# A change to a kernel

A Trainium2 kernel in Tile for eight cores. Each change is traced through the code before it is run; then its result is given, and at the end why.

## The inputs

From the reference program:

~~~python
kernel_name = 'mk_macaron_d1_jaxref_r8_aeec90'
_drawn_inputs = setup_float32
def setup_float32(seed: int=0):
    np.random.seed(seed)
    _w = jnp.asarray
    def _L0_attn_setup():
        import jax, jax.numpy as jnp
        import numpy as np
        B, L, D, P = (4, 512, 128, 32)
        EPS = 1e-08
        def _feature_map(x):
            return jax.nn.elu(x) + 1.0
        key = jax.random.key(0)
        kx, kq, kk, kv, kp = jax.random.split(key, 5)
        x = jax.random.normal(kx, (B, L, D), dtype=jnp.float32)
        scale = 1.0 / np.sqrt(D)
        Wq = jax.random.uniform(kq, (D, D), jnp.float32, -scale, scale)
        Wk = jax.random.uniform(kk, (D, D), jnp.float32, -scale, scale)
        Wv = jax.random.uniform(kv, (D, D), jnp.float32, -scale, scale)
        g = jax.random.normal(kp, (D, P), dtype=jnp.float32)
        proj, _ = jnp.linalg.qr(g, mode='reduced')
        return {'x': x, 'Wq': Wq, 'Wk': Wk, 'Wv': Wv, 'proj': proj}
    _L0_attn_in = _L0_attn_setup()
    def _L0_ffn_setup():
        import jax, jax.numpy as jnp
        import numpy as np
        D_MODEL = 128
        D_FF = 512
        N_EXPERTS = 4
        key = jax.random.key(0)
        ks = jax.random.split(key, 8)
        s_in = 1.0 / np.sqrt(D_MODEL)
        s_ff = 1.0 / np.sqrt(D_FF)
        x = jax.random.normal(ks[0], (4, 256, D_MODEL), dtype=jnp.float32)
        W1 = jax.random.uniform(ks[1], (N_EXPERTS, D_MODEL, D_FF), jnp.float32, -s_in, s_in)
        b1 = jax.random.uniform(ks[2], (N_EXPERTS, D_FF), jnp.float32, -s_in, s_in)
        W2 = jax.random.uniform(ks[3], (N_EXPERTS, D_FF, D_MODEL), jnp.float32, -s_ff, s_ff)
        b2 = jax.random.uniform(ks[4], (N_EXPERTS, D_MODEL), jnp.float32, -s_ff, s_ff)
        Wg = jax.random.uniform(ks[5], (D_MODEL, N_EXPERTS), jnp.float32, -s_in, s_in)
        bg = jax.random.uniform(ks[6], (N_EXPERTS,), jnp.float32, -s_in, s_in)
        return {'x': x, 'W1': W1, 'b1': b1, 'W2': W2, 'b2': b2, 'Wg': Wg, 'bg': bg}
    _L0_ffn_in = _L0_ffn_setup()
    _d = {'L0_attn_x': _L0_attn_in['x'], 'L0_attn_Wq': _L0_attn_in['Wq'], 'L0_attn_Wk': _L0_attn_in['Wk'], 'L0_attn_Wv': _L0_attn_in['Wv'], 'L0_attn_proj': _L0_attn_in['proj'], 'L0_ffn_W1': _L0_ffn_in['W1'], 'L0_ffn_b1': _L0_ffn_in['b1'], 'L0_ffn_W2': _L0_ffn_in['W2'], 'L0_ffn_b2': _L0_ffn_in['b2'], 'L0_ffn_Wg': _L0_ffn_in['Wg'], 'L0_ffn_bg': _L0_ffn_in['bg']}
    _x0 = _d['L0_attn_x']
    _d['L0_attn_x'] = jax.random.normal(jax.random.fold_in(jax.random.key(0), 1), (2, 2048, 128), dtype=_x0.dtype)
    del _x0
    return _d
def setup_float32(seed=0):
    import zlib
    import numpy as np
    out = dict(_drawn_inputs(seed))
    spreads = {}
    factors = {}
    for name, (base, spread) in spreads.items():
        noise = np.random.default_rng([zlib.crc32(name.encode()), seed]).standard_normal(out[name].shape)
        drawn = base * np.exp(spread * noise) if base else spread * noise
        out[name] = jnp.asarray(drawn.astype(out[name].dtype))
    for name, factor in factors.items():
        out[name] = (out[name] * factor).astype(out[name].dtype)
    return out
def setup_inputs():
    return {k: jnp.asarray(v).astype(jnp.bfloat16) for k, v in setup_float32(0).items()}
~~~

## The kernel

This version passes the check below.

~~~python
import numpy as np
import ml_dtypes
from concourse import bass, mybir
BF = mybir.dt.bfloat16
F32 = mybir.dt.float32
ALU = mybir.AluOpType
ACT = mybir.ActivationFunctionType
AX = mybir.AxisListType
PS = bass.MemoryType.PSUM
def input_shard_spec():
    return {"L0_attn_x": (None, ("core_a", "core_b", "hbm"), None)}
def _tables():
    ident = np.eye(128, dtype=np.float32)
    cen = np.eye(128, dtype=np.float32)
    cen[127, :] = -1.0
    cen[:, 127] = 0.0
    return np.concatenate([ident, cen], axis=1).astype(ml_dtypes.bfloat16)
def kernel(tc, ins, outs):
    nc = tc.nc
    out = outs[0]
    V, S, G, T = nc.vector, nc.scalar, nc.gpsimd, nc.tensor
    groups = [list(range(8))]
    with (
        tc.tile_pool(name="const", bufs=1) as cp,
        tc.tile_pool(name="work", bufs=2) as wp,
        tc.tile_pool(name="ps_h", bufs=2, space=PS) as ph,
        tc.tile_pool(name="ps_y", bufs=1, space=PS) as py,
    ):
        ybank = [py.tile([128, 512], F32, name=f"ybank{i}") for i in range(2)]
        mbank = [py.tile([128, 512], F32, name=f"mbank{i}") for i in range(2)]
        ctr = {"y": 0, "m": 0}
        def pmt(dt=F32):
            h = mbank[ctr["m"] % 2]
            ctr["m"] += 1
            return h[:] if dt == F32 else h[:].bitcast(BF)
        def yt():
            ctr["y"] += 1
            return ybank[ctr["y"] % 2][:, 0:256].rearrange("p (c d) -> p c d", c=2)
        tab_d = nc.inline_tensor(_tables(), name="tables")
        xin = cp.tile([128, 2, 2, 128], BF, name="xin")
        nc.sync.dma_start(out=xin[:], in_=ins["L0_attn_x"][:, :, :].rearrange("b (p c) d -> p b c d", c=2))
        tab = cp.tile([128, 256], BF, name="tab")
        nc.sync.dma_start(out=tab[:], in_=tab_d[:, :])
        ident, cen = tab[:, 0:128], tab[:, 128:256]
        w1 = [cp.tile([128, 2, 512], BF, name=f"w1_{i}") for i in range(2)]
        w1p = cp.tile([128, 4, 512], BF, name="w1p")
        for i in range(2):
            nc.sync.dma_start(out=w1[i][:], in_=ins["L0_ffn_W1"][2 * i : 2 * i + 2].rearrange("e d f -> d e f"))
        wsrc = cp.tile([128, 512], BF, name="wsrc")
        V.memset(wsrc[:], 0.0)
        actw = cp.tile([128, 8], F32, name="actw")
        S.activation(actw[:], wsrc[:, 0:8], ACT.Gelu)
        wgh = cp.tile([128, 2, 4], BF, name="wgh")
        V.memset(wgh[:], 0.0)
        xnT = [cp.tile([128, 256], BF, name=f"xnT{i}") for i in range(2)]
        for i in range(2):
            V.memset(xnT[i][:], 1.0)
        row0 = cp.tile([128, 128], BF, name="row0")
        V.memset(row0[:], 0.0)
        V.memset(row0[0:1], 1.0)
        b2r = cp.tile([128, 4, 128], BF, name="b2r")
        V.memset(b2r[:], 0.0)
        G.dma_start(out=w1p[127:128], in_=ins["L0_ffn_b1"][:, :].unsqueeze(0))
        wg = cp.tile([128, 4], BF, name="wg")
        nc.sync.dma_start(out=wg[:], in_=ins["L0_ffn_Wg"][:, :])
        nc.sync.dma_start(out=wgh[127:128, 0, :], in_=ins["L0_ffn_bg"][:].unsqueeze(0))
        w2 = [cp.tile([128, 2, 4, 128], BF, name=f"w2_{i}") for i in range(2)]
        nc.sync.dma_start(out=w2[0][:], in_=ins["L0_ffn_W2"][0:2].rearrange("e (p c) d -> p e c d", c=4))
        nc.sync.dma_start(out=b2r[0:1], in_=ins["L0_ffn_b2"][:, :].unsqueeze(0))
        nc.sync.dma_start(out=w2[1][:], in_=ins["L0_ffn_W2"][2:4].rearrange("e (p c) d -> p e c d", c=4))
        proj = cp.tile([128, 32], BF, name="proj")
        nc.sync.dma_start(out=proj[:], in_=ins["L0_attn_proj"][:, :])
        wqkv = cp.tile([128, 3, 128], BF, name="wqkv")
        for i, nm in enumerate(("Wk", "Wq", "Wv")):
            nc.sync.dma_start(out=wqkv[:, i], in_=ins["L0_attn_" + nm][:, :])
        mhalf = cp.tile([128, 2], F32, name="mhalf")
        G.memset(mhalf[:], -0.5)
        kfp = [cp.tile([128, 2, 128], BF, name=f"kfp{i}") for i in range(2)]
        for i in range(2):
            G.memset(kfp[i][:], 0.0)
        def warm(n, cols=512):
            p = ph.tile([128, 1024], F32, name="ph")
            for _ in range(n):
                T.matmul(p[:, 0:cols], lhsT=wsrc[:, 0:128], rhs=wsrc[:, 0:cols], start=True, stop=True)
        def stats(x):
            st = wp.tile([128, 2, 6], F32, name="st")
            mv = wp.tile([128, 2, 2], F32, name="mv")
            for c in range(2):
                V.bn_stats(st[:, c], x[:, c])
            for c in range(2):
                V.bn_aggr(mv[:, c], st[:, c])
            rs = wp.tile([128, 2], F32, name="rs")
            ve = wp.tile([128, 2], F32, name="ve")
            G.tensor_scalar(ve[:], mv[:, :, 1], 1e-5, None, ALU.add)
            G.tensor_tensor(rs[:], ve[:], mhalf[:], ALU.pow)
            return mv, rs
        def apply(x, mv, rs):
            xn = wp.tile([128, 2, 128], BF, name="xn")
            for c in range(2):
                V.tensor_scalar(xn[:, c], x[:, c], mv[:, c, 0:1], rs[:, c : c + 1], ALU.subtract, ALU.mult)
            return xn
        def transposed(xn):
            pt = pmt(BF)
            for c in range(2):
                T.transpose(pt[:, c * 128 : (c + 1) * 128], xn[:, c], ident)
            return pt[:, 0:256]
        def evac_xnT(b, pt):
            V.tensor_copy(xnT[b][0:127], pt[0:127])
        gs = {}
        def W1(b, e):
            hp = ph.tile([128, 1024], F32, name="ph")
            for fc in range(4):
                T.matmul(hp[:, fc * 256 : (fc + 1) * 256], lhsT=w1p[:, e, fc::4], rhs=xnT[b][:], start=True, stop=True)
            g = wp.tile([128, 4, 256], BF, name=f"g{e}")
            S.activation(g[:].rearrange("p a b -> p (a b)"), hp[:], ACT.Gelu)
            gs[b, e] = g
        def gate(b):
            xT = xnT[b]
            lg = pmt()
            for c in range(2):
                for k in range(2):
                    T.matmul(lg[:, c * 4 : c * 4 + 4], lhsT=xT[:, c * 128 : (c + 1) * 128], rhs=wgh[:, k], start=(k == 0), stop=(k == 1))
            lv = lg[:, 0:8].rearrange("p (c e) -> p c e", c=2)
            mx = wp.tile([128, 2], F32, name="mx")
            V.tensor_reduce(mx[:], lv, AX.X, ALU.max)
            m1 = wp.tile([128, 2, 4], F32, name="m1")
            V.tensor_tensor(m1[:], lv, mx[:].unsqueeze(2).broadcast_to([128, 2, 4]), ALU.is_ge)
            n = wp.tile([128, 2, 2], F32, name="n")
            G.tensor_scalar(n[:], m1[:, :, 1:3], -1.0, 1.0, ALU.mult, ALU.add)
            P = wp.tile([128, 2, 4], F32, name="P")
            G.memset(P[:, :, 0:1], 0.5)
            G.tensor_scalar(P[:, :, 1:2], m1[:, :, 0:1], -0.5, 0.5, ALU.mult, ALU.add)
            G.tensor_tensor(P[:, :, 2:3], P[:, :, 1:2], n[:, :, 0:1], ALU.mult)
            G.tensor_tensor(P[:, :, 3:4], P[:, :, 2:3], n[:, :, 1:2], ALU.mult)
            m = wp.tile([128, 2, 4], F32, name="m")
            G.tensor_tensor(m[:], m1[:], P[:], ALU.mult)
            return m
        def W2(b, e):
            yp = yt()
            g = gs[b, e]
            T.matmul(yp, lhsT=row0[:], rhs=b2r[:, e].unsqueeze(1).broadcast_to([128, 2, 128]), start=True, stop=False, skip_group_check=True)
            for c in range(2):
                for fc in range(4):
                    T.matmul(
                        yp[:, c],
                        lhsT=g[:, fc, c * 128 : (c + 1) * 128],
                        rhs=w2[e // 2][:, e % 2, fc],
                        start=False,
                        stop=(c == 1 and fc == 3),
                        skip_group_check=True,
                    )
            return yp
        def comb(yp, e, m, acc, y):
            for c in range(2):
                V.scalar_tensor_tensor(y[:, c], yp[:, c], m[:, c, e : e + 1], acc[:, c], ALU.mult, ALU.add)
        def subm(x, mv):
            xc = wp.tile([128, 2, 128], BF, name="xc")
            for c in range(2):
                V.tensor_scalar(xc[:, c], x[:, c], mv[:, c, 0:1], None, ALU.subtract)
            return xc
        def qkv(pt):
            xT = wp.tile([128, 256], BF, name="xTa")
            V.tensor_copy(xT[:], pt)
            pp = ph.tile([128, 1024], F32, name="ph")
            for c in range(2):
                T.matmul(pp[:, c * 64 : c * 64 + 64], lhsT=xT[:, c * 128 : (c + 1) * 128], rhs=wall[:, 0:64], start=True, stop=True)
            for c in range(2):
                T.matmul(pp[:, 512 + c * 128 : 640 + c * 128], lhsT=xT[:, c * 128 : (c + 1) * 128], rhs=wall[:, 64:192], start=True, stop=True)
            return pp
        def feat_h(pp, rs):
            hs = wp.tile([128, 2, 64], F32, name="hs")
            V.tensor_tensor(hs[:], pp[:, 0:128].rearrange("p (c k) -> p c k", c=2), rs[:].unsqueeze(2).broadcast_to([128, 2, 64]), ALU.mult)
            ek = wp.tile([128, 2, 64], F32, name="ek")
            S.activation(ek[:], hs[:], ACT.Exp)
            rl = wp.tile([128, 2, 64], F32, name="rl")
            V.tensor_scalar(rl[:], hs[:], 0.0, None, ALU.max)
            return ek, rl
        def feat_k(b, ek, rl):
            V.scalar_tensor_tensor(kfp[b][:, :, 0:32], ek[:, :, 0:32], 1.0, rl[:, :, 0:32], ALU.min, ALU.add)
        def vals(pp, rs):
            v = wp.tile([128, 2, 128], BF, name="v")
            for c in range(2):
                S.mul(v[:, c], pp[:, 512 + c * 128 : 640 + c * 128], rs[:, c : c + 1])
            return v
        def kvmm(b, v):
            kv = pmt()
            for c in range(2):
                T.matmul(kv[:, 0:128], lhsT=kfp[b][:, c], rhs=v[:, c], start=(c == 0), stop=(c == 1))
            return kv
        def kvsend(b, kv):
            kvs = wp.tile([32, 128], BF, name="kvs")
            V.tensor_copy(kvs[:], kv[0:32, 0:128])
            with tc.collective(replica_groups=groups, shared_outs=[every[b][:]], sems=1, stream=f"kv{b}") as cc:
                (recv,) = cc.sems
                inc = cc.remote_dma_broadcast_einops(every[b][:], kvs[:], remote_sem=recv, repeat="R (h p) f -> S (R p) h f", sizes={"h": 2})
                cc.wait_inc(recv, inc, acquire=[every[b][:]])
        def qfeat1(ek, rl):
            qf = wp.tile([128, 2, 32], F32, name="qf")
            V.scalar_tensor_tensor(qf[:], ek[:, :, 32:64], 1.0, rl[:, :, 32:64], ALU.min, ALU.add)
            return qf
        def qfeat2(qf):
            z = wp.tile([128, 2], F32, name="z")
            V.tensor_reduce(z[:], qf[:], AX.X, ALU.add)
            return z
        def qfeat3(z):
            V.tensor_scalar(z[:], z[:], 1e-8, None, ALU.add)
            V.reciprocal(z[:], z[:])
        def qfeat4(qf, z):
            qz = wp.tile([128, 2, 32], BF, name="qz")
            V.tensor_tensor(qz[:], qf[:], z[:].unsqueeze(2).broadcast_to([128, 2, 32]), ALU.mult)
            qr = wp.tile([128, 4, 8, 16], BF, name="qr")
            V.tensor_copy(qr[:], qz[:].rearrange("p c (h k) -> p (c h) k", h=2).unsqueeze(2).broadcast_to([128, 4, 8, 16]))
            return qr
        def qtrans(qz):
            qT = wp.tile([128, 4, 128], BF, name="qT")
            pt = pmt(BF)
            for c in range(2):
                for h in range(2):
                    i = 2 * c + h
                    T.transpose(
                        pt[:, i * 128 : i * 128 + 128],
                        qz[:, i].rearrange("p r k -> p (r k)"),
                        ident,
                    )
            S.copy(qT[:].rearrange("p a b -> p (a b)"), pt[:, 0:512])
            return qT
        def attn_num(b, qT):
            nm = pmt()
            for c in range(2):
                for h in range(2):
                    T.matmul(nm[:, c * 128 : c * 128 + 128], lhsT=qT[:, 2 * c + h], rhs=every[b][:, h], start=(h == 0), stop=(h == 1))
            return nm[:, 0:256]
        def attn_add(nm, x, y):
            V.tensor_tensor(y[:].rearrange("p a b -> p (a b)"), nm, x[:].rearrange("p a b -> p (a b)"), ALU.add)
        def send_out(b):
            with tc.collective(replica_groups=groups, shared_outs=[gat[b][:]], sems=1, stream=f"out{b}") as cc:
                (recv,) = cc.sems
                inc = cc.remote_dma_broadcast_einops(gat[b][:], x3[b][:].rearrange("p c d -> p (c d)"), remote_sem=recv, repeat="R p f -> S p R f")
                cc.wait_inc(recv, inc, acquire=[gat[b][:]])
            nc.sync.dma_start(out=out[b].rearrange("(r p c) d -> p r (c d)", r=8, c=2), in_=gat[b][:])
        x1 = [cp.tile([128, 2, 128], F32, name=f"x1_{b}") for b in range(2)]
        x2 = [cp.tile([128, 2, 128], F32, name=f"x2_{b}") for b in range(2)]
        x3 = [cp.tile([128, 2, 128], BF, name=f"x3_{b}") for b in range(2)]
        every = [cp.tile([128, 2, 128], BF, name=f"every{b}") for b in range(2)]
        gat = [cp.tile([128, 8, 256], BF, name=f"gat{b}") for b in range(2)]
        wall = cp.tile([128, 192], BF, name="wall")
        def center(i):
            pw = ph.tile([128, 1024], F32, name="ph")
            for k in range(2):
                T.matmul(pw[:, k * 512 : k * 512 + 512], lhsT=cen, rhs=w1[i][:, k], start=True, stop=True)
            return pw
        def fill(n):
            for _ in range(n):
                T.matmul(ybank[0][:, 256:512], lhsT=wsrc[:, 0:128], rhs=wsrc[:, 0:256], start=True, stop=True)
        def body():
            warm(6)
            mv0, rs0 = stats(xin[:, 0])
            mv1, rs1 = stats(xin[:, 1])
            pw = center(0)
            for k in range(2):
                S.copy(w1p[0:127, k], pw[0:127, k * 512 : k * 512 + 512])
            xn0 = apply(xin[:, 0], mv0, rs0)
            pw = center(1)
            S.copy(w1p[0:127, 2], pw[0:127, 0:512])
            pt0 = transposed(xn0)
            evac_xnT(0, pt0)
            V.tensor_copy(w1p[0:127, 3], pw[0:127, 512:1024])
            xn1 = apply(xin[:, 1], mv1, rs1)
            W1(0, 0)
            pg = pmt()
            T.matmul(pg[:, 0:4], lhsT=cen, rhs=wg[:], start=True, stop=True)
            V.tensor_copy(wgh[0:127, 0], pg[0:127, 0:4])
            V.tensor_tensor(wgh[0:127, 1], pg[0:127, 0:4], wgh[0:127, 0], ALU.subtract)
            W1(0, 1)
            m0 = gate(0)
            pt1 = transposed(xn1)
            evac_xnT(1, pt1)
            W1(0, 2)
            y = W2(0, 0)
            comb(y, 0, m0, xin[:, 0], x1[0])
            m1 = gate(1)
            W1(0, 3)
            pq = pmt()
            for i in range(2):
                T.matmul(pq[:, i * 32 : i * 32 + 32], lhsT=wqkv[:, i], rhs=proj[:], start=True, stop=True)
            V.tensor_copy(wall[:, 0:64], pq[:, 0:64])
            pv = pmt(BF)
            T.transpose(pv[:, 0:128], wqkv[:, 2], ident)
            V.tensor_copy(wall[:, 64:192], pv[:, 0:128])
            y = W2(0, 1)
            comb(y, 1, m0, x1[0], x1[0])
            W1(1, 0)
            y = W2(0, 2)
            comb(y, 2, m0, x1[0], x1[0])
            W1(1, 1)
            y = W2(0, 3)
            comb(y, 3, m0, x1[0], x1[0])
            W1(1, 2)
            mv, rsA = stats(x1[0])
            xc = subm(x1[0], mv)
            y = W2(1, 0)
            W1(1, 3)
            pt = transposed(xc)
            comb(y, 0, m1, xin[:, 1], x1[1])
            y1 = W2(1, 1)
            pp = qkv(pt)
            comb(y1, 1, m1, x1[1], x1[1])
            ek, rl = feat_h(pp, rsA)
            v = vals(pp, rsA)
            y2 = W2(1, 2)
            y3 = W2(1, 3)
            feat_k(0, ek, rl)
            qf = qfeat1(ek, rl)
            comb(y2, 2, m1, x1[1], x1[1])
            z = qfeat2(qf)
            kv = kvmm(0, v)
            kvsend(0, kv)
            comb(y3, 3, m1, x1[1], x1[1])
            qfeat3(z)
            mv, rsB = stats(x1[1])
            qz = qfeat4(qf, z)
            xc = subm(x1[1], mv)
            fill(4)
            qT0 = qtrans(qz)
            fill(4)
            pt = transposed(xc)
            fill(2)
            pp = qkv(pt)
            fill(2)
            ek, rl = feat_h(pp, rsB)
            v = vals(pp, rsB)
            nm = attn_num(0, qT0)
            attn_add(nm, x1[0], x2[0])
            fill(4)
            feat_k(1, ek, rl)
            qf = qfeat1(ek, rl)
            mv, rsC = stats(x2[0])
            kv = kvmm(1, v)
            kvsend(1, kv)
            fill(6)
            z = qfeat2(qf)
            qfeat3(z)
            qz = qfeat4(qf, z)
            qT1 = qtrans(qz)
            xn = apply(x2[0], mv, rsC)
            fill(6)
            pt = transposed(xn)
            evac_xnT(0, pt)
            W1(0, 0)
            m0 = gate(0)
            W1(0, 1)
            nm = attn_num(1, qT1)
            attn_add(nm, x1[1], x2[1])
            mv, rsD = stats(x2[1])
            y = W2(0, 0)
            comb(y, 0, m0, x2[0], x2[0])
            W1(0, 2)
            xn = apply(x2[1], mv, rsD)
            y = W2(0, 1)
            pt = transposed(xn)
            evac_xnT(1, pt)
            comb(y, 1, m0, x2[0], x2[0])
            W1(0, 3)
            y = W2(0, 2)
            comb(y, 2, m0, x2[0], x2[0])
            W1(1, 0)
            y = W2(0, 3)
            m1 = gate(1)
            comb(y, 3, m0, x2[0], x3[0])
            W1(1, 1)
            y = W2(1, 0)
            send_out(0)
            comb(y, 0, m1, x2[1], x2[1])
            W1(1, 2)
            y = W2(1, 1)
            comb(y, 1, m1, x2[1], x2[1])
            W1(1, 3)
            y = W2(1, 2)
            comb(y, 2, m1, x2[1], x2[1])
            y = W2(1, 3)
            comb(y, 3, m1, x2[1], x3[1])
            send_out(1)
        E = mybir.EngineType
        with tc.manual_schedule(engines={E.PE, E.DVE, E.Activation, E.Pool}):
            body()
~~~

## The check

Each version is built for the chip and then run in the instruction-level simulator with its race detector on. The run must end, and the outputs must be finite and agree with the reference within bounds. A version can fail by a data race, a semaphore race, a deadlock, NaN or inf, wrong values, a read of memory that it has not written, or a refusal by the build. The simulator fills memory that was never written with NaN and refuses most reads of bytes that still belong to an earlier tile. Tile gives a tile its slot at its first write; tiles of one tag take their slots in the order in which the code first writes them, while other ready work may be reordered; a deadlock over slots is found when the kernel is built.

## Change 1, to the kernel above

~~~diff
--- before.py
+++ after.py
@@ -1,6 +1,7 @@
 import numpy as np
 import ml_dtypes
 from concourse import bass, mybir
+from concourse.libnrt import TRN2_NUM_CORES_PER_NODE, PhysicalAddress, get_dma_mask_from_physical, logical_to_physical_core_id
 BF = mybir.dt.bfloat16
 F32 = mybir.dt.float32
 ALU = mybir.AluOpType
@@ -77,7 +78,10 @@
         G.memset(mhalf[:], -0.5)
         kfp = [cp.tile([128, 2, 128], BF, name=f"kfp{i}") for i in range(2)]
         for i in range(2):
-            G.memset(kfp[i][:], 0.0)
+            V.memset(kfp[i][:], 0.0)
+        gat = [cp.tile([128, 8, 256], BF, name=f"gat{b}") for b in range(2)]
+        for b in range(2):
+            G.memset(gat[b][:], 0.0)
         def warm(n, cols=512):
             p = ph.tile([128, 1024], F32, name="ph")
             for _ in range(n):
@@ -190,10 +194,8 @@
         def kvsend(b, kv):
             kvs = wp.tile([32, 128], BF, name="kvs")
             V.tensor_copy(kvs[:], kv[0:32, 0:128])
-            with tc.collective(replica_groups=groups, shared_outs=[every[b][:]], sems=1, stream=f"kv{b}") as cc:
-                (recv,) = cc.sems
-                inc = cc.remote_dma_broadcast_einops(every[b][:], kvs[:], remote_sem=recv, repeat="R (h p) f -> S (R p) h f", sizes={"h": 2})
-                cc.wait_inc(recv, inc, acquire=[every[b][:]])
+            inc = cc.remote_dma_broadcast_einops(every[b][:], kvs[:], remote_sem=cc.sems[b], repeat="R (h p) f -> S (R p) h f", sizes={"h": 2})
+            cc.wait_inc(cc.sems[b], inc, acquire=[every[b][:]])
         def qfeat1(ek, rl):
             qf = wp.tile([128, 2, 32], F32, name="qf")
             V.scalar_tensor_tensor(qf[:], ek[:, :, 32:64], 1.0, rl[:, :, 32:64], ALU.min, ALU.add)
@@ -233,16 +235,23 @@
         def attn_add(nm, x, y):
             V.tensor_tensor(y[:].rearrange("p a b -> p (a b)"), nm, x[:].rearrange("p a b -> p (a b)"), ALU.add)
         def send_out(b):
-            with tc.collective(replica_groups=groups, shared_outs=[gat[b][:]], sems=1, stream=f"out{b}") as cc:
-                (recv,) = cc.sems
-                inc = cc.remote_dma_broadcast_einops(gat[b][:], x3[b][:].rearrange("p c d -> p (c d)"), remote_sem=recv, repeat="R p f -> S p R f")
-                cc.wait_inc(recv, inc, acquire=[gat[b][:]])
+            src = x3[b][:].rearrange("p c d -> p (c d)")
+            for arm in tc.SwitchCoreId([mybir.EngineType.Pool], n=narms):
+                rank = arm.logical % 8
+                ps = arm.pa.phys
+                pd = logical_to_physical_core_id(arm.logical - rank, arm.node_id_4, trn_type="TRN2")
+                pa = PhysicalAddress.from_phys(pd)
+                mask = get_dma_mask_from_physical(ps, pd)
+                cc.remote_dma(gat[b][:, rank], src, remote_sem=cc.sems[2 + b], pid=pa.pnc, routing_id=pa.rid, dma_engine_mask=mask)
+                if rank == 0:
+                    peers = [logical_to_physical_core_id(arm.logical + r, arm.node_id_4, trn_type="TRN2") for r in range(8)]
+                    total = sum(bin(get_dma_mask_from_physical(p, pd)).count("1") for p in peers)
+                    cc.wait_inc(cc.sems[2 + b], total, acquire=[gat[b][:]])
             nc.sync.dma_start(out=out[b].rearrange("(r p c) d -> p r (c d)", r=8, c=2), in_=gat[b][:])
         x1 = [cp.tile([128, 2, 128], F32, name=f"x1_{b}") for b in range(2)]
         x2 = [cp.tile([128, 2, 128], F32, name=f"x2_{b}") for b in range(2)]
         x3 = [cp.tile([128, 2, 128], BF, name=f"x3_{b}") for b in range(2)]
         every = [cp.tile([128, 2, 128], BF, name=f"every{b}") for b in range(2)]
-        gat = [cp.tile([128, 8, 256], BF, name=f"gat{b}") for b in range(2)]
         wall = cp.tile([128, 192], BF, name="wall")
         def center(i):
             pw = ph.tile([128, 1024], F32, name="ph")
@@ -381,5 +390,10 @@
             comb(y, 3, m1, x2[1], x3[1])
             send_out(1)
         E = mybir.EngineType
-        with tc.manual_schedule(engines={E.PE, E.DVE, E.Activation, E.Pool}):
+        narms = 4 * TRN2_NUM_CORES_PER_NODE
+        shared = [t[:] for t in (*every, *gat)]
+        with (
+            tc.manual_schedule(engines={E.PE, E.DVE, E.Activation, E.Pool}),
+            tc.collective(replica_groups=groups, shared_outs=shared, sems=4) as cc,
+        ):
             body()
~~~

### Trace

1. The hunks in order:
 - The import adds four names for core ids and DMA masks.
 - `kfp[i]` memsets move from `G` to `V`. `gat` (2 tiles, [128, 8, 256] bf16, 4096 bytes per partition each) moves up and gains `G.memset(gat[b][:], 0.0)`.
 - `kvsend` loses its own collective and uses `cc.sems[b]` on `every[b]`.
 - `send_out` replaces the broadcast by a switch on Pool: one `cc.remote_dma` per arm into `gat[b][:, rank]`, and a wait on `cc.sems[2 + b]` only where `rank == 0`. The later `gat` allocation is deleted.
 - The end defines `narms` and `shared`, and opens one collective with four semaphores around `body()`.

2. Names. `cc` and `narms` appear inside functions defined before them, but those functions run only from `body()`. By then both `narms = 4 * TRN2_NUM_CORES_PER_NODE` and `as cc` are bound. `every` and `gat` both exist before `shared` is formed. `gat` has one allocation before and after, so the space is unchanged. The names close.

3. `kfp`. The padding columns 32 to 127 of each half are read as weights in `kvmm`, and only columns 0:32 are rewritten by `feat_k`. The new `V.memset` covers the whole [128, 2, 128] tile in SBUF, a legal Vector write. It is traced before `feat_k(0)` and `kvmm(0)`, so the zero columns exist under the same name. The write to 0:32 is also on Vector, and the tracked overlap orders it.

4. Could Pool's memset of `gat` hit PSUM or reach an illegal operand? `gat` comes from `cp`, which is SBUF, and 2048 bf16 elements per partition are written. Legal. Its neighbours among the printed `G` calls are `G.memset(mhalf[:], -0.5)` before and the statistics work of `body()` after. They touch other tiles. The Trainium skill's GPSIMD page warns that consecutive Pool instructions do not synchronise the Q7 cores, but each memset here writes its own tile and reads none, so that hazard has no reader.

5. `kvsend`, first trip, b = 0: `kvs` is written from `kv[0:32, 0:128]`, sent to `every[0]`, and `cc.wait_inc(cc.sems[0], inc, acquire=[every[0][:]])` follows. Second trip, b = 1: `cc.sems[1]`, `every[1]`. Can an increment of trip 1 satisfy trip 0's wait? The indices 0 and 1 are different, and `send_out` uses 2 and 3. Each of the four semaphores has one wait per core and one send from each peer. No value is shared between two phases.

6. The removed collectives took their entry handshakes with them. Does a peer now write `every[b]` or `gat[b]` too early? `every[b]` is written only by the remote data, once, and read only by `attn_num(b)` after the acquire. `gat[b]` has one local writer, the memset, traced before the collective opens with `shared=[*every, *gat]`. The outer collective names all four buffers as shared outputs, so its entry stands after the memsets in traced order. No local write to any of the four follows entry. How entry signals readiness is not printed. No printed line writes these bytes late.

7. The arms by hand. Logical 0: `rank` = 0, `pd` is core 0's physical id, the target slice is `gat[b][:, 0]`, and the mask is from core 0 to itself. Logical 3: `rank` = 3, `arm.logical - rank` = 0, slice `gat[b][:, 3]`. Logical 7: slice 7, the same destination. Logical 8 would give rank 0 of the next group, destination 8. Source shape is [128, 256] from `x3[b]` rearranged; destination `gat[b][:, rank]` is [128, 256]. Shapes agree, and eight disjoint slices of 512 bytes fill the 4096 bytes.

8. The count. `total` adds the set bits of `get_dma_mask_from_physical(p, pd)` for logical +0 to +7, the same function and argument order (source, destination) as each sender's `mask`. If the increment is one per selected engine, as the Trainium skill's DMA page describes for participating engines' completion writes, the sum is the full count and no partial arrival can meet it. The builder's exact increment for `remote_dma` is not printed.

9. Deadlock. Rank 0's Pool waits for eight sends in `send_out(0)`. Does Pool owe anything before those sends? Each peer's send depends on `x3[0]`, written by Vector in `comb(y, 3, m0, x2[0], x3[0])`. Both `gate` calls and all `stats` calls, the only Pool work in the second layer, are traced earlier. After `send_out(0)` the remaining work until `send_out(1)` is PE, Activation and Vector. Rank 0's own send precedes its wait in its arm. Peers do not wait on `sems[2]` before their sends in `send_out(0)`, so no cycle forms.

10. The output DMA reads all of `gat[b]` on every core. On rank 0 the acquire in the arm orders the read after all eight slices. On ranks 1 to 7 nothing remote arrives; the bytes are the memset zeros, written under that name before the read. So no uninitialised read or NaN, and no remote writer to race with.

11. Values. Rank 0's `out` rearrangement `(r p c) d -> p r (c d)` gets r from the slice index, which matches the sharding of `L0_attn_x` if rank order follows the shard order, as the former `S p R f` broadcast placed it. Ranks 1 to 7 store zeros in their own `out`. Does the check compare them? On rank 0 the kernel returns the full result, and the deciding line, which core's copy is compared, is left out. The zero fill serves only cores that hold no result, which fits a root-only gather whose result is taken from the first core.

12. Weighing. The riskiest new access is the store of `gat[b]` after the switch; on rank 0 `cc.wait_inc(cc.sems[2 + b], total, acquire=[gat[b][:]])` closes it, and elsewhere `G.memset(gat[b][:], 0.0)`. No race, cycle or illegal operand shows. The remaining danger is wrong values on seven cores, should every copy be compared. The forecast leans to a pass, with wrong values as the main alternative.

Verdict before the run: it passes the check (chance of passing: 60 in 100).

### Result

The version passed the check.

## Why change 1 passed

A near version read memory that it had not written, or went out of bounds:

~~~text
concourse.bass_interp.WorkerFailure: Worker process crashed during simulation: 2 (exit code 1), 3 (exit code 1), 4 (exit code 1), 5 (exit code 1), 6 (exit code 1), 7 (exit code 1), 8 (exit code 1)
Worker 2 raised RuntimeError: Attempt to read data for sbuf tensor gat0_163 (id: 34) accessed memory that's uninitialized
(The other workers' errors are in this exception's `raised`, and on stderr.)
~~~

From that version to this one:

~~~diff
--- before.py
+++ after.py
@@ -79,5 +79,8 @@
         kfp = [cp.tile([128, 2, 128], BF, name=f"kfp{i}") for i in range(2)]
         for i in range(2):
-            G.memset(kfp[i][:], 0.0)
+            V.memset(kfp[i][:], 0.0)
+        gat = [cp.tile([128, 8, 256], BF, name=f"gat{b}") for b in range(2)]
+        for b in range(2):
+            G.memset(gat[b][:], 0.0)
         def warm(n, cols=512):
             p = ph.tile([128, 1024], F32, name="ph")
@@ -242,4 +245,6 @@
                 cc.remote_dma(gat[b][:, rank], src, remote_sem=cc.sems[2 + b], pid=pa.pnc, routing_id=pa.rid, dma_engine_mask=mask)
                 if rank == 0:
+                    peers = [logical_to_physical_core_id(arm.logical + r, arm.node_id_4, trn_type="TRN2") for r in range(8)]
+                    total = sum(bin(get_dma_mask_from_physical(p, pd)).count("1") for p in peers)
                     cc.wait_inc(cc.sems[2 + b], total, acquire=[gat[b][:]])
             nc.sync.dma_start(out=out[b].rearrange("(r p c) d -> p r (c d)", r=8, c=2), in_=gat[b][:])
@@ -248,5 +253,4 @@
         x3 = [cp.tile([128, 2, 128], BF, name=f"x3_{b}") for b in range(2)]
         every = [cp.tile([128, 2, 128], BF, name=f"every{b}") for b in range(2)]
-        gat = [cp.tile([128, 8, 256], BF, name=f"gat{b}") for b in range(2)]
         wall = cp.tile([128, 192], BF, name="wall")
         def center(i):
@@ -388,7 +392,4 @@
         E = mybir.EngineType
         narms = 4 * TRN2_NUM_CORES_PER_NODE
-        total = 0
-        for r in range(8):
-            total += bin(get_dma_mask_from_physical(r, 0)).count("1")
         shared = [t[:] for t in (*every, *gat)]
         with (
~~~

On cores other than each group's rank 0, no peer sends into `gat[b]`, because every arm addresses `pd`, the core at `arm.logical - rank`. Yet `nc.sync.dma_start(out=out[b]...` stands outside the switch, so every core reads the whole of `gat[b]`. What keeps this right is `G.memset(gat[b][:], 0.0)`, which stands in the code before the collective opens.

The near version lacks that memset, and `gat` is merely allocated. Its run stopped with `Attempt to read data for sbuf tensor gat0_163` as uninitialized on worker 2. The eight workers appear numbered from 1, so the seven that crashed, 2 to 8, are likely ranks 1 to 7, and worker 1, likely rank 0, is not listed. The message names no instruction, but the output store is the only printed reader of `gat[0]`. Of the other differing lines, the `kfp` memsets move to Vector and touch no byte of `gat`, and those that recompute `total` per arm concern rank 0's count and write no byte of `gat` on a non-root core.

On rank 0 the declared gain on `cc.sems[2 + b]` with `acquire=[gat[b][:]]` makes the store wait for the slices. The deciding rule is the check's: memory read must have been written. The code shows who wrote it.

On a chip. No chip run of this version is shown, and a pass in the simulator leaves that open.

The trace in hindsight. The forecast was right. Step 10 decided it: on ranks 1 to 7 only the memset writes `gat[b]`.

Step 5 is false at "Each of the four semaphores has one wait per core and one send from each peer": `cc.sems[2]` and `cc.sems[3]` receive sends only on rank 0, since all arms send to `pd`, and only rank 0's arms announce a count; the join of the arms pads the others up to it.

Step 9 is false at "Rank 0's Pool waits for eight sends": `cc.wait_inc` executes nothing by default and the later store of `gat[b]` waits.

Steps 6, 8 and 11 rested on unprinted lines: how entry signals readiness, the increment of `remote_dma`, and which copy is compared. The pass settles, in the simulator, that no race was reported, that the count was met and that zeros on the other cores are accepted.

To carry over. When a broadcast becomes a send to one root, check on every non-root core who writes the receive buffer before any read that all cores still execute.
